# Attention and layer-norm phase: Vector-engine placement of the output-weight splits, and the last half-tile's gain and shift moved from GpSimd to Vector

A Trainium2 kernel in raw Bass, reviewed for correctness before it was run.

## The reference

~~~python
import numpy as np
import jax
import jax.numpy as jnp
def _softmax(x, axis=-1):
    return jax.nn.softmax(x, axis=axis)
def _gelu(x):
    return jax.nn.gelu(x, approximate=True)
def _silu(x):
    return jax.nn.silu(x)
def _sigmoid(x):
    return jax.nn.sigmoid(x)
def _layernorm(x, axis=-1, eps=1e-05):
    m = jnp.mean(x, axis=axis, keepdims=True)
    v = jnp.var(x, axis=axis, keepdims=True)
    return (x - m) / jnp.sqrt(v + eps)
def _scatter_add(tgt, idx, src, axis=0):
    return tgt.at[idx].add(src)
def _segment_sum(src, seg, n):
    return jax.ops.segment_sum(src, seg, n)
kernel_name = 'mk_xattn_seq_d2_seqx_r4_de951d'
def setup_inputs(seed: int=0):
    np.random.seed(seed)
    _w = jnp.asarray
    def _rec_inputs():
        import jax
        import jax.numpy as jnp
        _rk = jax.random.key(seed)
        x = -0.000125 + 0.9999 * jax.random.normal(jax.random.fold_in(_rk, 1), (4, 512, 1024), jnp.float32)
        _lenS = 512 - jax.random.randint(jax.random.fold_in(_rk, 7), (4,), 0, max(1, 512 // 4) + 1, jnp.int32)
        _lenS2 = 64 - jax.random.randint(jax.random.fold_in(_rk, 8), (4,), 0, max(1, 64 // 4) + 1, jnp.int32)
        _ctx_4096P = jax.random.normal(jax.random.fold_in(_rk, 11), (4, 16, 1024), jnp.float32)
        _ctx_4096c = jax.random.dirichlet(jax.random.fold_in(_rk, 511), 0.3 * jnp.ones((16,), jnp.float32), (4, 64))
        _ctx_4096t = jnp.einsum('bsk,bkd->bsd', _ctx_4096c, _ctx_4096P)
        _ctx_4096t = _ctx_4096t * jax.lax.rsqrt(jnp.mean(jnp.square(_ctx_4096t)) + 1e-12) * 0.953939
        ctx_4096 = 3.56107e-06 + 0.0156241 * (_ctx_4096t + 0.3 * jax.random.normal(jax.random.fold_in(_rk, 611), (4, 64, 1024), jnp.float32))
        _validS = jnp.arange(512)[None, :] < _lenS[:, None]
        _validS2 = jnp.arange(64)[None, :] < _lenS2[:, None]
        _causal = jnp.tril(jnp.ones((512, 512), dtype=bool))
        mask_BxS2_ik0 = jnp.where(jnp.broadcast_to(_validS2[:, :], (4, 64)), 0, 1).astype(jnp.int32)
        return (x, ctx_4096, mask_BxS2_ik0)
    x, ctx_4096, mask_BxS2_ik0 = _rec_inputs()
    def _L0_xattn_setup():
        import jax, jax.numpy as jnp
        import numpy as np
        R = 64
        SCALING = 32.0 / R
        key = jax.random.key(seed)
        k1, k2, k3, k4 = jax.random.split(key, 4)
        B, S, H, NA, NB = (4, 512, 1024, 4, 8)
        x = jax.random.normal(k1, (B, S, H), dtype=jnp.float32)
        lora_A = jax.random.normal(k2, (NA, R, H), dtype=jnp.float32) * (1.0 / np.sqrt(H))
        lora_B = jax.random.normal(k3, (NB, H, R), dtype=jnp.float32) * (1.0 / np.sqrt(R))
        router_W = jax.random.normal(k4, (NB, H), dtype=jnp.float32) * (1.0 / np.sqrt(H))
        router_b = jnp.zeros((NB,), dtype=jnp.float32)
        return {'x': x, 'lora_A': lora_A, 'lora_B': lora_B, 'router_W': router_W, 'router_b': router_b}
    _L0_xattn_all = _L0_xattn_setup()
    _L0_xattn_in = {k: v for k, v in _L0_xattn_all.items() if k in ('lora_B', 'router_W', 'router_b')}
    del _L0_xattn_all
    def _L1_xattn_setup():
        import jax, jax.numpy as jnp
        import numpy as np
        H = 1024
        NH = 32
        HD = H // NH
        key = jax.random.key(seed)
        ks = jax.random.split(key, 12)
        B, L, V = (2, 256, 256)
        s = 1.0 / np.sqrt(H)
        return {'hidden_states': jax.random.normal(ks[0], (B, L, H), jnp.float32), 'vision_features': jax.random.normal(ks[1], (B, V, H), jnp.float32), 'attention_mask': jax.random.randint(ks[2], (B, V), 0, 2, jnp.int32), 'Wq': jax.random.normal(ks[3], (H, H), jnp.float32) * s, 'bq': jnp.zeros((H,), jnp.float32), 'Wk': jax.random.normal(ks[4], (H, H), jnp.float32) * s, 'bk': jnp.zeros((H,), jnp.float32), 'Wv': jax.random.normal(ks[5], (H, H), jnp.float32) * s, 'bv': jnp.zeros((H,), jnp.float32), 'Wo': jax.random.normal(ks[6], (H, H), jnp.float32) * s, 'bo': jnp.zeros((H,), jnp.float32), 'ln_g': jnp.ones((H,), jnp.float32), 'ln_b': jnp.zeros((H,), jnp.float32)}
    _L1_xattn_all = _L1_xattn_setup()
    _L1_xattn_in = {k: v for k, v in _L1_xattn_all.items() if k in ('Wq', 'bq', 'Wk', 'bk', 'Wv', 'bv', 'Wo', 'bo', 'ln_g', 'ln_b')}
    del _L1_xattn_all
    return {'x': x, 'ctx_4096': ctx_4096, 'mask_BxS2_ik0': mask_BxS2_ik0, 'L0_xattn_lora_B': _L0_xattn_in['lora_B'], 'L0_xattn_router_W': _L0_xattn_in['router_W'], 'L0_xattn_router_b': _L0_xattn_in['router_b'], 'L1_xattn_Wq': _L1_xattn_in['Wq'], 'L1_xattn_bq': _L1_xattn_in['bq'], 'L1_xattn_Wk': _L1_xattn_in['Wk'], 'L1_xattn_bk': _L1_xattn_in['bk'], 'L1_xattn_Wv': _L1_xattn_in['Wv'], 'L1_xattn_bv': _L1_xattn_in['bv'], 'L1_xattn_Wo': _L1_xattn_in['Wo'], 'L1_xattn_bo': _L1_xattn_in['bo'], 'L1_xattn_ln_g': _L1_xattn_in['ln_g'], 'L1_xattn_ln_b': _L1_xattn_in['ln_b']}
def reference(x, ctx_4096, mask_BxS2_ik0, L0_xattn_lora_B, L0_xattn_router_W, L0_xattn_router_b, L1_xattn_Wq, L1_xattn_bq, L1_xattn_Wk, L1_xattn_bk, L1_xattn_Wv, L1_xattn_bv, L1_xattn_Wo, L1_xattn_bo, L1_xattn_ln_g, L1_xattn_ln_b):
    import jax
    import jax.numpy as jnp
    def _L0_xattn_ref(x, lora_A, lora_B, router_W, router_b):
        import jax, jax.numpy as jnp
        import numpy as np
        R = 64
        SCALING = 32.0 / R
        logits = jnp.einsum('bsh,nh->bsn', x, router_W) + router_b
        w = jax.nn.softmax(logits, axis=-1)
        a_sum = jnp.einsum('bsh,arh->bsr', x, lora_A)
        y = jnp.einsum('bsr,nhr->bsnh', a_sum, lora_B)
        upd = jnp.einsum('bsn,bsnh->bsh', w, y)
        out = x + SCALING * upd
        return jnp.nan_to_num(out, nan=0.0, posinf=10000.0, neginf=-10000.0)
    def _L1_xattn_ref(hidden_states, vision_features, attention_mask, Wq, bq, Wk, bk, Wv, bv, Wo, bo, ln_g, ln_b):
        import jax, jax.numpy as jnp
        import numpy as np
        H = 1024
        NH = 32
        HD = H // NH
        B, L, _ = hidden_states.shape
        Vn = vision_features.shape[1]
        Q = (hidden_states @ Wq.T + bq).reshape(B, L, NH, HD)
        K = (vision_features @ Wk.T + bk).reshape(B, Vn, NH, HD)
        Vv = (vision_features @ Wv.T + bv).reshape(B, Vn, NH, HD)
        scores = jnp.einsum('blhd,bvhd->bhlv', Q, K) / np.sqrt(HD).astype(np.float32)
        mask = (attention_mask != 0)[:, None, None, :]
        scores = jnp.where(mask, scores, -jnp.inf)
        attn = jax.nn.softmax(scores, axis=-1)
        ctx = jnp.einsum('bhlv,bvhd->blhd', attn, Vv).reshape(B, L, H)
        attn_out = ctx @ Wo.T + bo
        x = hidden_states + attn_out
        mu = jnp.mean(x, axis=-1, keepdims=True)
        var = jnp.mean(jnp.square(x - mu), axis=-1, keepdims=True)
        return (x - mu) / jnp.sqrt(var + 1e-05) * ln_g + ln_b
    x = _L0_xattn_ref(x, ctx_4096, L0_xattn_lora_B, L0_xattn_router_W, L0_xattn_router_b)
    x = _L1_xattn_ref(x, ctx_4096, mask_BxS2_ik0, L1_xattn_Wq, L1_xattn_bq, L1_xattn_Wk, L1_xattn_bk, L1_xattn_Wv, L1_xattn_bv, L1_xattn_Wo, L1_xattn_bo, L1_xattn_ln_g, L1_xattn_ln_b)
    return x
_drawn_inputs = setup_inputs
def setup_inputs(seed=0):
    import zlib
    import numpy as np
    out = dict(_drawn_inputs(seed))
    spreads = {'L0_xattn_router_b': (0.0, 0.567),
     'L1_xattn_bq': (0.0, 0.8),
     'L1_xattn_bk': (0.0, 0.8),
     'L1_xattn_bv': (0.0, 0.1),
     'L1_xattn_bo': (0.0, 0.1),
     'L1_xattn_ln_g': (1.0, 0.2),
     'L1_xattn_ln_b': (0.0, 0.1)}
    factors = {'L1_xattn_Wq': 8.0, 'L1_xattn_Wk': 8.0, 'L1_xattn_Wv': 6.226}
    for name, (base, spread) in spreads.items():
        noise = np.random.default_rng([zlib.crc32(name.encode()), seed]).standard_normal(out[name].shape)
        drawn = base * np.exp(spread * noise) if base else spread * noise
        out[name] = jnp.asarray(drawn.astype(out[name].dtype))
    for name, factor in factors.items():
        out[name] = (out[name] * factor).astype(out[name].dtype)
    return out
~~~

## The kernel before

This version passed the check below.

Parts that the change does not touch are left out, as marked.

~~~python
from contextlib import ExitStack
import concourse.bass as bass
from concourse import mybir
F32 = mybir.dt.float32
F32R = mybir.dt.float32r
I32 = mybir.dt.int32
U8 = mybir.dt.uint8
ALU = mybir.AluOpType
ACT = mybir.ActivationFunctionType
AX_X = mybir.AxisListType.X
P = 128
NB = 4
TOK = 512
H = 1024
KC = H // P
U = 256
UB = TOK // U
TU = U // P
CB = UB * KC
NH = 32
HD = H // NH
HPC = P // HD
V = 64
R = 64
NR = 8
RC = NR * R // P
LOG = R + NR
SCALE = float(HD) ** -0.5
LORA_SCALE = 32.0 / R
FAR = 3.0e38
ACT_HEADS = 4
EXPS = ACT_HEADS + 1
EPS = 1e-5
REGION_3 = max(2 * KC * U + 2 * RC * U + 6 * U + 2 * U // 4, 4 * TU * HPC * V + 8 * U + 8 * U + 4 * U + 2 * KC * V)
REGION_4 = max(4 * U + 2 * NR * R + KC * LOG + 8 * P * TU + H + NR + TU * (R + 2 * NR + 3) + 64, 2 * H)
def live(i, n, per):
    return n < per and (not isinstance(i, int) or i * per + n >= 0)
def wait(eng, sem, value):
    if not isinstance(value, int) or value > 0:
        eng.wait_ge(sem, value)
def xattn_kernel(nc, xT, ctxT, mask, BT, rWT, rb, WqT, bq, WkT, bk, WvT, bv, WoT, bo, ln_g, ln_b, out):
# ... lines 42 to 45 left out
    hn_d = nc.dram_tensor("h_rows", (NB, UB, U, H), F32, kind="Internal").ap()
    q_d = nc.dram_tensor("q_cols", (NB, UB, KC // 2, P, 2 * U), F32, kind="Internal").ap()
    k_d = nc.dram_tensor("keys", (NB, P, KC, V), F32, kind="Internal").ap()
    v_d = nc.dram_tensor("values", (NB * V, H), F32, kind="Internal").ap()
# ... lines 50 to 54 left out
    with ExitStack() as ctx:
        def sb(name, shape, dt=F32, stack=ctx):
            return stack.enter_context(nc.sbuf_tensor(name, shape, dt))
        def sem(name):
            return ctx.enter_context(nc.semaphore(name))
# ... lines 60 to 74 left out
        HK = KC // 2
# ... lines 76 to 126 left out
        with ExitStack() as s:
            g_b = sb("g_b", [P, H], F32, s)
            lb_b = sb("lb_b", [P, H], F32, s)
        sb("region4", [P, REGION_4], F32)
        with ExitStack() as s:
            stage = [sb(f"stage{k}", [P, H], F32, s) for k in range(4)]
        z_sb = [sb(f"z_sb{k}", [P, H]) for k in range(4)]
        k_sb = [sb(f"k_sb{k}", [P, NB * V]) for k in range(2)]
        v_sb = sb("v_sb", [P, H // 2])
        s_min = [sb(f"s_min{k}", [P, TU * HPC]) for k in range(2)]
        s_sum = [sb(f"s_sum{k}", [P, TU * HPC]) for k in range(2)]
        s_inv = [sb(f"s_inv{k}", [P, TU * HPC]) for k in range(2)]
        mask_b = sb("mask_b", [P, V])
        stats = sb("stats", [P, 2, 6])
        mv = sb("mv", [P, 2])
        log_var = sb("log_var", [P, 1])
        guess = sb("guess", [P, 1])
        nudge = sb("nudge", [P, 1])
        rstd = sb("rstd", [P, 1])
        offset = sb("offset", [P, 1])
        ps = ctx.enter_context(nc.psum_tensor("ps", [P, 8, 512], F32))
        ps_al = ps[:, 0, 0:TU * LOG].rearrange("p (t n) -> p t n", t=TU)
        ps_u = [ps[:, 1, :], ps[:, 2, :]]
        ps_up = [ps[:, 3, 0:U], ps[:, 4, 0:U]]
        ps_hn = [ps[:, 5, 0:U], ps[:, 2, 0:U]]
        ps_q = [ps[:, 6, 0:U], ps[:, 7, 0:U]]
        ps_kv = [ps[:, 6, :], ps[:, 7, :]]
        ps_s = [ps[:, 0, :], ps[:, 1, :]]
        ps_t = [ps[:, 2, :].rearrange("p (g n) -> p g n", g=2), ps[:, 3, :].rearrange("p (g n) -> p g n", g=2)]
        ps_v = [ps[:, 4, 0:U], ps[:, 5, 0:U]]
        ps_o = [ps[:, 6, :], ps[:, 7, :]]
        ident_set, ident_ready = sem("ident_set"), sem("ident_ready")
        small_in, ctx_in, router_in = sem("small_in"), sem("ctx_in"), sem("router_in")
        wk_in, wv_in = [sem(f"wk_in{k}") for k in range(2)], [sem(f"wv_in{k}") for k in range(2)]
        k_stored, v_stored = [sem(f"k_stored{k}") for k in range(2)], sem("v_stored")
        stage_in = [sem(f"stage_in{k}") for k in range(4)]
        stage_hi, stage_lo = sem("stage_hi"), sem("stage_lo")
        x_in = [sem(f"x_in{u}") for u in range(2)]
        mask_step, a_step = sem("mask_step"), sem("a_step")
        k_mm, k_out, v_mm, v_out = sem("k_mm"), sem("k_out"), sem("v_mm"), sem("v_out")
        al_mm, route, route_exp = sem("al_mm"), sem("route"), sem("route_exp")
        u_ready, ut_mm, uhi_done, ulo_done = sem("u_ready"), sem("ut_mm"), sem("uhi_done"), sem("ulo_done")
        up_mm, t_ready, f_ready = sem("up_mm"), sem("t_ready"), sem("f_ready")
        sign_step, sign_ready, h_ready = sem("sign_step"), sem("sign_ready"), sem("h_ready")
        hhi_done, hlo_done = sem("hhi_done"), sem("hlo_done")
        hn_mm, hn_copied = sem("hn_mm"), sem("hn_copied")
        hn_stored = [sem(f"hn_stored{k}") for k in range(2)]
        q_mm, q_copied = sem("q_mm"), sem("q_copied")
        q_stored = [sem(f"q_stored{k}") for k in range(2)]
        v_zeroed = sem("v_zeroed")
        gain_in, zeroed, k_in, v_in = sem("gain_in"), sem("zeroed"), sem("k_in"), sem("v_in")
        khi_done, klo_done, vhi_done, vlo_done = sem("khi_done"), sem("klo_done"), sem("vhi_done"), sem("vlo_done")
        mask_set = sem("mask_set")
        q_in = [sem(f"q_in{k}") for k in range(2)]
        qhi_done, qlo_done = sem("qhi_done"), sem("qlo_done")
        s_mm, s_scaled, min_done = sem("s_mm"), sem("s_scaled"), sem("min_done")
        exp_done, inv_done, p_ready = sem("exp_done"), sem("inv_done"), sem("p_ready")
        sub_done, sum_done = sem("sub_done"), sem("sum_done")
        pt_mm, phi_done, plo_done = sem("pt_mm"), sem("phi_done"), sem("plo_done")
        pv_mm, chi_done, clo_done = sem("pv_mm"), sem("chi_done"), sem("clo_done")
        o_mm, z_ready, bn_done, ag_done = sem("o_mm"), sem("z_ready"), sem("bn_done"), sem("ag_done")
        log_done, guess_done, nudge_done = sem("log_done"), sem("guess_done"), sem("nudge_done")
        rstd_done, offset_done, norm_done = sem("rstd_done"), sem("offset_done"), sem("norm_done")
        gain_done, out_ready = sem("gain_done"), sem("out_ready")
        res_in = [sem(f"res_in{k}") for k in range(4)]
        out_stored = [sem(f"out_stored{k}") for k in range(4)]
        ALL = NB * CB
        def phase_a_over(eng):
            for k in range(2):
                eng.wait_ge(q_stored[k], 16 * ALL // 4)
                eng.wait_ge(hn_stored[k], 16 * ALL // 4)
        UNIT_A = ["route", "q0", "rows", "q1", "expand", "q2", "u0", "u1", "q3", "u2", "q4", "u3", "u4", "q5", "u5",
                  "q6", "u6", "u7", "flush", "q7"]
        KEYS_VALUES = ((0, 1), (2,), (3,), (4, 5), (6,), (7,), (8,), (9, 10, 11))
        def run_unit_a(i, p, stages):
            for what in UNIT_A:
                if what[0] == "q":
                    if live(i, p - 1, UB):
                        stages["query"](i, KC * (p - 1) + int(what[1]))
                    else:
                        for group in KEYS_VALUES[int(what[1])]:
                            stages["project"](group)
                elif what == "rows":
                    if live(i, p - 1, UB):
                        stages[what](i, p - 1)
                elif what[0] == "u":
                    stages["update"](i, KC * p + int(what[1]))
                else:
                    stages[what](i, p)
        def run_phase_a(eng, stages):
            for p in range(UB):
                run_unit_a(0, p, stages)
            with eng.Fori(1, NB) as i:
                for p in range(UB):
                    run_unit_a(i, p, stages)
            stages["rows"](NB - 1, UB - 1)
        def run_phase_b(eng, step, last_query):
            for i in range(2):
                for m in range(CB):
                    step(i, m)
                    if i == 0 and m < KC:
                        last_query(m)
            with eng.Fori(2, NB) as i:
                for m in range(CB):
                    step(i, m)
            for m in range(CB, 2 * CB + 6):
                step(NB - 1, m)
        PLACE = (("k", 1, 0), ("k", 3, 1), ("v", 4, 0), ("v", 6, 1))
        WO_LOADS = (5, 6, 8, 9)
        WO_SPLITS = (4, 5, 7, 8, 10, 11, 13, 14)
        def part_of(b_part, w_part, n):
            if n < RC:
                return b_part[:, n:n + 1, :]
            if n < RC + KC:
                return w_part[:, n - RC:n - RC + 1, :]
            half, pair = (n - RC - KC) // 4, (n - RC - KC) % 4
            return w_part[:, 2 * pair:2 * pair + 2, half * (H // 2):(half + 1) * (H // 2)]
        def staged(n):
            return stage[n % 4][:].rearrange("p (a n) -> p a n", a=2 if n >= RC + KC else 1)
        def output_group(m):
            p, c = m // KC, m % KC
# ... lines 248 to 250 left out
        def _(sp):
# ... lines 252 to 341 left out
            def load_res(i, n):
                wait(sp, out_stored[n % 4], 16 * (i + n // 4))
                sp.dma_start(z_sb[n % 4][:], hn_tiles[4 * i + n]).then_inc(res_in[n % 4], 16)
            def store_out(i, n):
                wait(sp, out_ready, 8 * i + 2 * n + 2)
                sp.dma_start(out_v[4 * i + n], z_sb[n % 4][:]).then_inc(out_stored[n % 4], 16)
            def step(i, m):
                p, c = m // KC, m % KC
                if isinstance(i, int) and i == 0:
                    if m == 0:
                        load_q(i, 0)
                    if m % 2 == 0 and m + 2 < CB:
                        load_q(i, m + 2)
                elif c % 2 == 0 and live(i, m, CB):
                    load_q(i, m)
                if m == 0:
                    load_kv(i)
                if isinstance(i, int) and i == 0:
                    if m in WO_LOADS:
                        load_weight(RC + KC + 4 + WO_LOADS.index(m))
                    if m == 9:
                        phase_a_over(sp)
                        sp.dma_start(g_b[:], ln_g.unsqueeze(0).to_broadcast([P, H])).then_inc(gain_in, 16)
                        sp.dma_start(lb_b[:], ln_b.unsqueeze(0).to_broadcast([P, H])).then_inc(gain_in, 16)
                    if m == 12:
                        sp.wait_ge(stage_lo, RC + KC + 5)
                if isinstance(i, int) and i == 1 and m == 0:
                    sp.wait_ge(stage_lo, RC + 2 * KC)
                for at, load, n in ((4, True, 2 * (p - 1)), (0, True, 2 * (p - 2) + 1),
                                    (1, False, 2 * (p - 3)), (5, False, 2 * (p - 3) + 1)):
                    if c == at and live(i, n, 4):
                        (load_res if load else store_out)(i, n)
            def last_query(m):
# ... lines 375 to 380 left out
        def _(pe):
            def three(dst, pairs, first=True, last=True):
                n = len(pairs)
                for j, (lh, ll, rh, rl) in enumerate(pairs):
                    pe.matmul(dst, lh, rh, start=(first and j == 0), stop=False)
                    pe.matmul(dst, lh, rl, start=False, stop=False)
                    mm = pe.matmul(dst, ll, rh, start=False, stop=(last and j == n - 1))
                return mm
            def a_and_logits(i, p):
# ... lines 390 to 437 left out
            def expand(i, p):
                u_transposed(i, p)
                if isinstance(i, int) and i == 0:
                    pe.wait_ge(stage_lo, RC)
            def query_in_turn(i, m):
                if isinstance(i, int) and i == 0 and m == 0:
                    pe.wait_ge(stage_lo, RC + KC)
                    pe.wait_ge(v_out, 4)
                query(i, m)
            def project(n):
                if n < KC:
                    if n >= 2:
                        pe.wait_ge(k_out, n - 1)
                    for k in range(KC):
                        if n == 0 and k % HK == 0:
                            pe.wait_ge(wk_in[k // HK], 16)
                        mm = pe.matmul(ps_kv[n % 2][:, 0:NB * V], wk_raw[k // HK][:, k % HK, n * P:(n + 1) * P],
                                       ctx_t[:, k, :], start=(k == 0), stop=(k == KC - 1))
                    mm.then_inc(k_mm, 1)
                else:
# ... lines 458 to 462 left out
                    for k in range(KC):
                        if n == KC and k % HK == 0:
                            pe.wait_ge(wv_in[k // HK], 16)
                        mm = pe.matmul(ps_kv[n % 2], ctx_t[:, k, t * P:(t + 1) * P],
# ... lines 467 to 511 left out
            def step(i, m):
# ... lines 513 to 517 left out
                if live(i, group, 8):
                    if isinstance(i, int) and 8 * i + group < 2 and part == 0:
                        pe.wait_ge(stage_lo, RC + KC + 4 * (8 * i + group + 1))
                    projection(i, group, part)
# ... lines 522 to 525 left out
        def _(dve):
            dve.wait_ge(ctx_in, 16)
            for n in range(3):
                if n >= 1:
                    dve.wait_ge(a_step, n)
                dve.tensor_tensor(a_rhs[:, :, 0:R], ctx_t[:, :, 0:R] if n == 0 else a_rhs[:, :, 0:R],
                                  ctx_t[:, :, (n + 1) * R:(n + 2) * R], ALU.add).then_inc(a_step, 1)
            def split_low(n):
                dve.wait_ge(stage_hi, n + 1)
                dve.tensor_tensor(part_of(b_lo, w_lo, n), staged(n), part_of(b_hi, w_hi, n), ALU.subtract).then_inc(stage_lo, 1)
            def mask_addend():
# ... lines 537 to 539 left out
                dve.wait_ge(mask_step, 1)
                dve.tensor_reduce(n_set[:], mask_f[:], AX_X, ALU.add).then_inc(mask_step, 1)
                dve.wait_ge(mask_step, 2)
                dve.reciprocal(n_inv[:], n_set[:]).then_inc(mask_step, 1)
                dve.tensor_scalar(flat, mask_i[:], 0.0, FAR, ALU.is_equal, ALU.mult).then_inc(mask_step, 1)
                dve.wait_ge(mask_step, 4)
                dve.tensor_scalar(n_set[:], n_inv[:], 0.0, None, ALU.mult).then_inc(mask_step, 1)
                dve.wait_ge(mask_step, 5)
                dve.tensor_tensor(mask_f[:], mask_f[:], n_set[:].unsqueeze(2).to_broadcast([P, NB, V]), ALU.add).then_inc(mask_step, 1)
            def router(i, p):
                done = 7 * (UB * i + p)
                bc = [P, TU, NR]
                wait(dve, al_mm, UB * i + p + 1)
                wait(dve, u_ready, TU * (UB * i + p))
                dve.tensor_tensor(lg[:], ps_al[:, :, R:LOG], rb_b[:].unsqueeze(1).to_broadcast(bc), ALU.add).then_inc(route, 1)
                dve.tensor_copy(a_sb[:], ps_al[:, :, 0:R]).then_inc(route, 1)
                wait(dve, route, done + 2)
# ... lines 557 to 559 left out
                wait(dve, route_exp, UB * i + p + 1)
                dve.tensor_reduce(lg_sum[:], lg[:], AX_X, ALU.add).then_inc(route, 1)
                wait(dve, route, done + 5)
                dve.reciprocal(lg_inv[:], lg_sum[:]).then_inc(route, 1)
                wait(dve, route, done + 6)
                dve.tensor_tensor(w_sb[:], lg[:], lg_inv[:].unsqueeze(2).to_broadcast(bc), ALU.mult).then_inc(route, 1)
                if isinstance(i, int) and i == 0 and p == 0:
                    for n in range(RC):
                        split_low(n)
            def u_low(i, p):
                for t in range(TU):
                    wait(dve, uhi_done, TU * (UB * i + p) + t + 1)
                    cols = slice(t * P, (t + 1) * P)
                    dve.tensor_tensor(u_lo[:, :, cols], ps_u[t].rearrange("p (j n) -> p j n", j=RC),
                                      u_hi[:, :, cols], ALU.subtract).then_inc(ulo_done, 1)
                if isinstance(i, int) and i == 0 and p == 0:
                    mask_addend()
            def add_x(i, m):
# ... lines 578 to 581 left out
                dve.scalar_tensor_tensor(t_sb[c % 2][:], ps_up[c % 2], LORA_SCALE, x_sb[u][:, c, :],
                                         ALU.mult, ALU.add).then_inc(t_ready, 1)
                wait(dve, t_ready, i * CB + m + 1)
                dve.tensor_scalar(pos[c % 2][:], t_sb[c % 2][:], 0.0, 1e4, ALU.is_gt, ALU.mult).then_inc(sign_step, 1)
                dve.tensor_scalar(neg[c % 2][:], t_sb[c % 2][:], 0.0, -1e4, ALU.is_lt, ALU.mult).then_inc(sign_step, 1)
                dve.tensor_scalar(finite[c % 2][:], t_sb[c % 2][:], 0.0, 0.0, ALU.mult, ALU.is_equal).then_inc(f_ready, 1)
            def keep_finite(i, m):
                dve.wait_ge(a_step, 3)
# ... lines 590 to 596 left out
            def copy_h_rows(i, m):
# ... lines 598 to 600 left out
                dve.tensor_tensor(hn_sb[c // 2 % 2][:, :, P * (c % 2):P * (c % 2) + P],
                                  ps_hn[c % 2].rearrange("p (t n) -> p t n", t=TU),
                                  bo_b[:, c * P:(c + 1) * P].unsqueeze(1).to_broadcast([P, TU, P]), ALU.add).then_inc(hn_copied, 1)
            def update(i, m):
                c = m % KC
# ... lines 606 to 620 left out
            def copy_values(n):
                if n == KC:
                    for k in range(HK):
                        split_low(RC + k)
                if n >= KC:
                    dve.wait_ge(v_mm, n - KC + 1)
# ... lines 627 to 629 left out
                if n == KC + 3:
                    for k in range(HK, KC):
                        split_low(RC + k)
            dve.wait_ge(router_in, 32)
            run_phase_a(dve, {"project": copy_values, "route": router, "expand": u_low, "update": update, "query": lambda i, m: None,
# ... lines 635 to 655 left out
            def scale_and_min(i, m):
# ... lines 657 to 660 left out
                dve.scalar_tensor_tensor(s_sb[c % 4][:], ps_s[c % 2].rearrange("p (h v) -> p h v", v=V), -SCALE,
                                         mask_b[:].unsqueeze(1).to_broadcast([P, TU * HPC, V]),
                                         ALU.mult, ALU.add).then_inc(s_scaled, 1)
                wait(dve, s_scaled, i * CB + m + 1)
                wait(dve, exp_done, EXPS * (i * CB + m - 1))
                dve.tensor_reduce(s_min[c % 2][:], s_sb[c % 4][:], AX_X, ALU.min).then_inc(min_done, 1)
            def inverse(i, m):
                c = m % KC
                wait(dve, exp_done, EXPS * (i * CB + m + 1))
                dve.tensor_reduce(s_sum[c % 2][:, ACT_HEADS:], s_sb[c % 4][:, ACT_HEADS:, :], AX_X, ALU.add).then_inc(sum_done, 1)
                wait(dve, sum_done, i * CB + m + 1)
                wait(dve, p_ready, i * CB + m - 1)
                dve.reciprocal(s_inv[m % 2][:], s_sum[m % 2][:]).then_inc(inv_done, 1)
            def p_low(i, m):
                wait(dve, phi_done, i * CB + m + 1)
                dve.tensor_tensor(p_lo[m % 2][:], ps_t[m % 2], p_hi[m % 2][:], ALU.subtract).then_inc(plo_done, 1)
            def ctx_low(i, m):
                c, u = m % KC, (m // KC) % UB
                wait(dve, chi_done, i * CB + m + 1)
                dve.scalar_tensor_tensor(act_lo[u][:, c, :], ps_v[c % 2], bv_c[:, c:c + 1], act_hi[u][:, c, :],
                                         ALU.add, ALU.subtract).then_inc(clo_done, 1)
            def residual(i, n):
                t, half = n // 2, n % 2
                z = z_sb[t % 4][:, half * 512:(half + 1) * 512]
                wait(dve, o_mm, 8 * i + n + 1)
                wait(dve, res_in[t % 4], 16 * (i + t // 4 + 1))
                dve.tensor_tensor(z, ps_o[half], z, ALU.add).then_inc(z_ready, 1)
                wait(dve, z_ready, 8 * i + n + 1)
                if half == 0:
                    wait(dve, offset_done, 4 * i + t)
                dve.bn_stats(stats[:, half, :], z).then_inc(bn_done, 1)
            def moments(i, n):
                dve.wait_ge(mask_step, 6)
                wait(dve, bn_done, 8 * i + 2 * n + 2)
                dve.bn_aggr(mv[:], stats[:].rearrange("p a b -> p (a b)")).then_inc(ag_done, 1)
            def newton(i, n):
                wait(dve, guess_done, 4 * i + n + 1)
                dve.tensor_scalar(nudge[:], mv[:, 1:2], EPS, guess[:, 0:1], ALU.add, ALU.mult).then_inc(nudge_done, 1)
                wait(dve, nudge_done, 12 * i + 3 * n + 1)
                dve.tensor_scalar(nudge[:], nudge[:], guess[:, 0:1], -0.5, ALU.mult, ALU.mult).then_inc(nudge_done, 1)
                wait(dve, nudge_done, 12 * i + 3 * n + 2)
                dve.tensor_scalar(nudge[:], nudge[:], 1.5, None, ALU.add).then_inc(nudge_done, 1)
                wait(dve, nudge_done, 12 * i + 3 * n + 3)
                wait(dve, norm_done, 4 * i + n)
                dve.tensor_tensor(rstd[:], nudge[:], guess[:], ALU.mult).then_inc(rstd_done, 1)
                wait(dve, rstd_done, 4 * i + n + 1)
                dve.tensor_scalar(offset[:], mv[:, 0:1], rstd[:, 0:1], -1.0, ALU.mult, ALU.mult).then_inc(offset_done, 1)
            def step(i, m):
                p, c = m // KC, m % KC
                if live(i, m - 2, CB):
                    scale_and_min(i, m - 2)
                if m == 1:
                    set_mask(i)
                for place, at, half in PLACE:
                    if m == at:
                        (k_low if place == "k" else v_low)(i, half)
                if live(i, m - 3, CB):
                    inverse(i, m - 3)
                if live(i, m - 7, CB):
                    ctx_low(i, m - 7)
                if live(i, m - 5, CB):
                    p_low(i, m - 5)
                if isinstance(i, int) and i == 0 and m in WO_SPLITS:
                    split_low(RC + KC + WO_SPLITS.index(m))
                if c % 2 == 0 and live(i, 4 * (p - 2) + c // 2, 8):
                    residual(i, 4 * (p - 2) + c // 2)
                for at, stage_, n in ((2, moments, 2 * (p - 2)), (3, newton, 2 * (p - 2)),
                                      (6, moments, 2 * (p - 2) + 1), (7, newton, 2 * (p - 2) + 1)):
                    if c == at and live(i, n, 4):
                        stage_(i, n)
            run_phase_b(dve, step, lambda m: None)
        @block.scalar
        def _(act):
            act.preload_act_table_set("natural_log_exp_and_others")
            def split_high(n):
                act.wait_ge(stage_in[n % 4], 16 * (n // 4 + 1))
                act.activation(part_of(b_hi, w_hi, n), staged(n), ACT.Copy).then_inc(stage_hi, 1)
            def router_exp(i, p):
                wait(act, route, 7 * (UB * i + p) + 4)
                act.activation(lg[:], lg[:], ACT.Exp).then_inc(route_exp, 1)
                if isinstance(i, int) and i == 0 and p == 0:
                    for n in range(RC):
                        split_high(n)
            def u_high(i, p):
                wait(act, up_mm, i * CB + KC * p)
                for t in range(TU):
                    wait(act, ut_mm, TU * (UB * i + p) + t + 1)
                    act.activation(u_hi[:, :, t * P:(t + 1) * P], ps_u[t].rearrange("p (j n) -> p j n", j=RC),
                                   ACT.Copy).then_inc(uhi_done, 1)
            def h_high(i, m):
                wait(act, h_ready, i * CB + m + 1)
                wait(act, q_mm, i * CB + KC * (m // KC - 1))
                act.activation(act_hi[m // KC][:, m % KC, :], h_t[m % 4][:], ACT.Copy).then_inc(hhi_done, 1)
            def copy_q(i, m):
                c = m % KC
                wait(act, q_mm, i * CB + m + 1)
                wait(act, q_stored[c // 2 % 2], i * 64 + 32 * (m // KC) + 16 * (c // 4))
                act.activation(q_sb[c // 2 % 2][:, c % 2, :], ps_q[c % 2], ACT.Identity, bias=bq_c[:, c:c + 1]).then_inc(q_copied, 1)
            def update(i, m):
                if m % KC >= 1:
                    h_high(i, m - 1)
            def flush(i, p):
                h_high(i, KC * p + KC - 1)
            def copy_keys(n):
                if n < KC:
                    if n == 0:
                        act.wait_ge(small_in, 80)
                    act.wait_ge(k_mm, n + 1)
                    if n >= 2:
                        act.wait_ge(k_stored[n % 2], 16 * (n // 2))
                    act.activation(k_sb[n % 2][:], ps_kv[n % 2][:, 0:NB * V], ACT.Identity, bias=bk_c[:, n:n + 1]).then_inc(k_out, 1)
                if n == KC:
                    act.wait_ge(k_mm, KC)
                    for k in range(HK):
                        split_high(RC + k)
                if n == KC + 3:
                    act.wait_ge(v_mm, 4)
                    for k in range(HK, KC):
                        split_high(RC + k)
            run_phase_a(act, {"project": copy_keys, "route": router_exp, "expand": u_high, "update": update, "query": copy_q, "flush": flush,
                              "rows": lambda i, p: None})
            act.wait_ge(up_mm, ALL)
            def k_high(i, half):
                cs = slice(4 * half, 4 * half + 4)
                if isinstance(i, int) and i == 0:
                    act.wait_ge(zeroed, 2)
                wait(act, k_in, 16 * i + 16)
                wait(act, s_mm, i * CB - 4 + 4 * half)
                for j in range(HPC):
                    rows, cols = slice(HD * j, HD * j + HD), slice(V * j, V * j + V)
                    act.activation(kbd_hi[rows, cs, cols], k_b[rows, cs, :], ACT.Copy).then_inc(khi_done, 1)
            def v_high(i, half):
                cs = slice(4 * half, 4 * half + 4)
                if isinstance(i, int) and i == 0:
                    act.wait_ge(v_zeroed, 2)
                wait(act, v_in, 32 * i + 32)
# ... lines 797 to 831 left out
            def normalise(i, n):
                z = z_sb[n % 4]
                wait(act, offset_done, 4 * i + n + 1)
                act.activation(z[:], z[:], ACT.Identity, bias=offset[:, 0:1], scale=rstd[:, 0:1]).then_inc(norm_done, 1)
            def step(i, m):
                p, c = m // KC, m % KC
# ... lines 838 to 846 left out
                if live(i, m - 2, CB):
                    exponential(i, m - 2)
                if isinstance(i, int) and i == 0 and m in WO_SPLITS:
                    k = WO_SPLITS.index(m)
                    act.wait_ge(q_mm, ALL - 4 if k < 4 else ALL)
                    split_high(RC + KC + k)
                for at, stage_, n in ((2, inverse_deviation, 2 * (p - 2)), (4, normalise, 2 * (p - 2)),
                                      (6, inverse_deviation, 2 * (p - 2) + 1), (0, normalise, 2 * (p - 3) + 1)):
                    if c == at and live(i, n, 4):
                        stage_(i, n)
            run_phase_b(act, step, lambda m: copy_q(NB - 1, KC * (UB - 1) + m))
        @block.gpsimd
        def _(pool):
            pool.memset(ident[:], 0.0).then_inc(ident_set, 1)
            pool.memset(eps_c[:], EPS).then_inc(ident_set, 1)
            pool.wait_ge(ident_set, 2)
            pool.affine_select(out=ident[:], in_=ident[:], compare_op=ALU.not_equal, fill=1.0, base=0,
                               pattern=[[-1, P]], channel_multiplier=1).then_inc(ident_ready, 1)
            def expand(i, p):
                for t in range(TU):
                    wait(pool, route, 7 * (UB * i + p) + 7)
                    wait(pool, ut_mm, TU * (UB * i + p) + t - 1)
                    pool.tensor_tensor(u_sb[t][:], a_sb[:, t, :].unsqueeze(1).to_broadcast([P, NR, R]),
                                       w_sb[:, t, :].unsqueeze(2).to_broadcast([P, NR, R]), ALU.mult).then_inc(u_ready, 1)
            def signs(i, m):
                wait(pool, sign_step, 2 * (i * CB + m) + 2)
                wait(pool, hn_mm, i * CB + m - 3)
                wait(pool, hlo_done, i * CB + m - 3)
                pool.tensor_tensor(h_t[m % 4][:], pos[m % 2][:], neg[m % 2][:], ALU.add).then_inc(sign_ready, 1)
            run_phase_a(pool, {"route": lambda i, p: None, "expand": expand, "update": signs,
                               "query": lambda i, m: None, "flush": lambda i, p: None,
                               "rows": lambda i, p: None, "project": lambda n: None})
            pool.wait_ge(up_mm, ALL)
            for z in (kbd_hi, kbd_lo):
                pool.memset(z[:].bitcast(F32), 0.0).then_inc(zeroed, 1)
            def q_low(i, m):
                wait(pool, qhi_done, i * CB + m + 1)
                pool.tensor_tensor(q_lo[m % 4][:], q_raw[m % KC // 2 % 2][:, m % 2, :], q_hi[m % 4][:],
                                   ALU.subtract).then_inc(qlo_done, 1)
            def normalise_p(i, m):
                wait(pool, inv_done, i * CB + m + 1)
                pool.tensor_tensor(s_sb[m % 4][:], s_sb[m % 4][:],
                                   s_inv[m % 2][:].unsqueeze(2).to_broadcast([P, TU * HPC, V]), ALU.mult).then_inc(p_ready, 1)
            def subtract_min(i, m):
                rest = s_sb[m % 4][:, ACT_HEADS:, :]
                wait(pool, min_done, i * CB + m + 1)
                pool.tensor_tensor(rest, rest, s_min[m % 2][:, ACT_HEADS:].unsqueeze(2).to_broadcast(
                    [P, TU * HPC - ACT_HEADS, V]), ALU.subtract).then_inc(sub_done, 1)
            def gain(i, n, half):
                cols = slice(half * 512, (half + 1) * 512)
                if isinstance(i, int) and 4 * i + n == 0 and half == 0:
                    pool.wait_ge(gain_in, 32)
                wait(pool, norm_done, 4 * i + n + 1)
                pool.tensor_tensor(z_sb[n % 4][:, cols], z_sb[n % 4][:, cols], g_b[:, cols], ALU.mult).then_inc(gain_done, 1)
            def shift(i, n, half):
                cols = slice(half * 512, (half + 1) * 512)
                wait(pool, gain_done, 8 * i + 2 * n + half + 1)
                pool.tensor_tensor(z_sb[n % 4][:, cols], z_sb[n % 4][:, cols], lb_b[:, cols], ALU.add).then_inc(out_ready, 1)
            def step(i, m):
                p, c = m // KC, m % KC
                if live(i, m, CB):
                    q_low(i, m)
                if live(i, m - 2, CB):
                    subtract_min(i, m - 2)
                if live(i, m - 3, CB):
                    normalise_p(i, m - 3)
                for at, stage_, n, half in (
                        (5, gain, 2 * (p - 2), 0), (6, gain, 2 * (p - 2), 1),
                        (7, shift, 2 * (p - 2), 0), (0, shift, 2 * (p - 3), 1),
                        (1, gain, 2 * (p - 3) + 1, 0), (2, gain, 2 * (p - 3) + 1, 1),
                        (3, shift, 2 * (p - 3) + 1, 0), (4, shift, 2 * (p - 3) + 1, 1)):
                    if c == at and live(i, n, 4):
                        stage_(i, n, half)
            run_phase_b(pool, step, lambda m: None)
def kernel(x, ctx_4096, mask_BxS2_ik0, L0_xattn_lora_B, L0_xattn_router_W, L0_xattn_router_b, L1_xattn_Wq, L1_xattn_bq,
           L1_xattn_Wk, L1_xattn_bk, L1_xattn_Wv, L1_xattn_bv, L1_xattn_Wo, L1_xattn_bo, L1_xattn_ln_g, L1_xattn_ln_b):
    import numpy as np
    import concourse.bacc as bacc
    from concourse.bass_utils import run_bass_kernel_spmd
    def lay(a, *axes):
        a = np.asarray(a)
        return np.ascontiguousarray(a.transpose(axes) if axes else a)
    def columns(a):
        return lay(np.asarray(a).reshape(KC, P), 1, 0)
    arrays = {
        "xT": lay(x, 0, 2, 1),
        "ctxT": lay(np.asarray(ctx_4096).reshape(NB * V, H), 1, 0),
        "mask": lay(mask_BxS2_ik0),
        "BT": lay(np.asarray(L0_xattn_lora_B), 0, 2, 1).reshape(NR * R, H),
        "rWT": lay(L0_xattn_router_W, 1, 0), "rb": lay(L0_xattn_router_b),
        "WqT": lay(L1_xattn_Wq, 1, 0), "bq": columns(L1_xattn_bq),
        "WkT": lay(L1_xattn_Wk, 1, 0), "bk": columns(L1_xattn_bk),
        "WvT": lay(L1_xattn_Wv, 1, 0), "bv": columns(L1_xattn_bv),
        "WoT": lay(L1_xattn_Wo, 1, 0), "bo": lay(L1_xattn_bo),
        "ln_g": lay(L1_xattn_ln_g), "ln_b": lay(L1_xattn_ln_b),
    }
    nc = bacc.Bacc("TRN2", target_bir_lowering=False, num_devices=1)
    args = [nc.dram_tensor(n, a.shape, mybir.dt.from_np(a.dtype), kind="ExternalInput").ap() for n, a in arrays.items()]
    out = nc.dram_tensor("out", (NB, TOK, H), F32, kind="ExternalOutput").ap()
    xattn_kernel(nc, *args, out)
    r = run_bass_kernel_spmd(nc, [arrays], core_ids=[0])
    return r.results[0]["out"]
~~~

## The change

The change trims waiting in the second phase. On the Vector engine, each low-part split of the output weight now comes one step after the Scalar engine's high-part split, so the in-order Vector queue is less likely to stall on `stage_hi` ahead of attention work. At the end, the final output tile's gain and shift are divided. GpSimd keeps columns 0 to 511, and the by then idle Vector engine does columns 512 to 1023, so both halves finish together and the last store starts sooner.

~~~diff
--- before.py
+++ after.py
@@ -186,9 +186,9 @@
         pv_mm, chi_done, clo_done = sem("pv_mm"), sem("chi_done"), sem("clo_done")
         o_mm, z_ready, bn_done, ag_done = sem("o_mm"), sem("z_ready"), sem("bn_done"), sem("ag_done")
         log_done, guess_done, nudge_done = sem("log_done"), sem("guess_done"), sem("nudge_done")
         rstd_done, offset_done, norm_done = sem("rstd_done"), sem("offset_done"), sem("norm_done")
-        gain_done, out_ready = sem("gain_done"), sem("out_ready")
+        gain_done, out_ready, last_gain = sem("gain_done"), sem("out_ready"), sem("last_gain")
         res_in = [sem(f"res_in{k}") for k in range(4)]
         out_stored = [sem(f"out_stored{k}") for k in range(4)]
         ALL = NB * CB
         def phase_a_over(eng):
@@ -715,21 +715,26 @@
                     if m == at:
                         (k_low if place == "k" else v_low)(i, half)
                 if live(i, m - 3, CB):
                     inverse(i, m - 3)
+                if isinstance(i, int) and i == 0 and m - 1 in WO_SPLITS:
+                    split_low(RC + KC + WO_SPLITS.index(m - 1))
                 if live(i, m - 7, CB):
                     ctx_low(i, m - 7)
                 if live(i, m - 5, CB):
                     p_low(i, m - 5)
-                if isinstance(i, int) and i == 0 and m in WO_SPLITS:
-                    split_low(RC + KC + WO_SPLITS.index(m))
                 if c % 2 == 0 and live(i, 4 * (p - 2) + c // 2, 8):
                     residual(i, 4 * (p - 2) + c // 2)
                 for at, stage_, n in ((2, moments, 2 * (p - 2)), (3, newton, 2 * (p - 2)),
                                       (6, moments, 2 * (p - 2) + 1), (7, newton, 2 * (p - 2) + 1)):
                     if c == at and live(i, n, 4):
                         stage_(i, n)
             run_phase_b(dve, step, lambda m: None)
+            z = z_sb[3][:, H // 2:]
+            dve.wait_ge(norm_done, 4 * NB)
+            dve.tensor_tensor(z, z, g_b[:, H // 2:], ALU.mult).then_inc(last_gain, 1)
+            dve.wait_ge(last_gain, 1)
+            dve.tensor_tensor(z, z, lb_b[:, H // 2:], ALU.add).then_inc(out_ready, 1)
         @block.scalar
         def _(act):
             act.preload_act_table_set("natural_log_exp_and_others")
             def split_high(n):
@@ -914,8 +919,10 @@
                         (5, gain, 2 * (p - 2), 0), (6, gain, 2 * (p - 2), 1),
                         (7, shift, 2 * (p - 2), 0), (0, shift, 2 * (p - 3), 1),
                         (1, gain, 2 * (p - 3) + 1, 0), (2, gain, 2 * (p - 3) + 1, 1),
                         (3, shift, 2 * (p - 3) + 1, 0), (4, shift, 2 * (p - 3) + 1, 1)):
+                    if isinstance(i, int) and (i, n, half) == (NB - 1, 3, 1):
+                        continue
                     if c == at and live(i, n, 4):
                         stage_(i, n, half)
             run_phase_b(pool, step, lambda m: None)
 def kernel(x, ctx_4096, mask_BxS2_ik0, L0_xattn_lora_B, L0_xattn_router_W, L0_xattn_router_b, L1_xattn_Wq, L1_xattn_bq,
~~~

## The check

The check is the build for the chip, then a run in the instruction-level simulator with its race detector on. The run must end, and the outputs must be finite and agree with the reference within bounds. The ways it can end:

A. it passes
B. a data race: two accesses to the same memory (SBUF, PSUM or DRAM) that nothing orders, a PSUM bank conflict among them
C. a semaphore race: a wait that different increments can meet, or an increment or clear that is not ordered with a wait and can change what the wait sees
D. deadlock or hang: instructions wait on each other for ever, whether the build finds the cycle, the simulator stops, or the run times out
E. NaN or inf turns up in an output or on the way
F. wrong values: finite, but they differ from the reference by more than the check allows
G. a read of memory that was never written or still holds another tile's data, or an access out of bounds
H. the build refuses the kernel: no space, an operand or instruction that the hardware rules do not allow, or a check of the builder such as low-precision accumulation
I. the chip stops the program with an error

## The review, before the run

**Tail: `out_ready` now has two producers.** This is the riskiest place. Before the change only GpSimd incremented `out_ready`, in program order, so a count named exact half-tiles. Now GpSimd gives 31 increments and Vector gives one, from `dve.tensor_tensor(z, z, lb_b[:, H // 2:], ALU.add).then_inc(out_ready, 1)`.

SP waits with `wait(sp, out_ready, 8 * i + 2 * n + 2)`. For i=3 the thresholds are 26, 28, 30 and 32. The 32 is sound, because only all 31 + 1 increments reach it. The other three are sound only if Vector's increment cannot come before them.

What holds Vector's increment back is `dve.wait_ge(norm_done, 4 * NB)`, then `last_gain`. The sixteenth `norm_done` is ACT's `normalise(3, 3)`. That needs `offset_done` 16, hence `newton(3, 3)`, `residual(3, 6)` and `residual(3, 7)`, hence `o_mm` and `res_in[3]`. SP issues `load_res(3, 3)` at m=24, after `out_stored[3]` reached 48, so batch 2's tile 3 is stored and 24 increments are certain.

Nothing in the chain needs GpSimd's work on tiles 0, 1 or 2 of batch 3. ACT's `normalise` does not wait for `gain_done` or `out_ready`. GpSimd's last attention duty, `normalise_p`, is at m=18, before all of these gains. SP reaches the three waits at m=25, 29 and 33, after that load, and only issues stores from there on.

Take threshold 30, for `z_sb[2]`. GpSimd may have finished `shift(3, 2, 0)`, giving 29, with `shift(3, 2, 1)` still writing columns 512 to 1023. Vector's increment for tile 3 makes 30, and SP stores `z_sb[2]` with half 1 unfinished. In the intended order the thirtieth increment is GpSimd's. Two different increments can meet the wait, and no semaphore orders them.

In likely timing Vector comes later, since two projection groups separate `normalise(3, 2)` from `normalise(3, 3)`. The values would then be right, but that is timing and not an order. The Trainium skill's architecture overview says engines run in parallel and synchronise only through semaphores. The race detector should object to the semaphore. The author did keep `gain_done` free of a second producer by adding `last_gain`; `out_ready` did not get the same care.

**Other tail checks, found safe.**
- The `continue` skips only (3, 3, 1), GpSimd's gain at m=34 and shift at m=36. The loop's non-int `i` is excluded and never reaches n=3.
- `gain_done` now totals 31; the largest wait, `shift(3, 3, 0)`, is 24+6+0+1 = 31.
- `z_sb[3]`: GpSimd touches columns 0:512 and Vector 512:1024, both after `norm_done` 16. The final store waits for 32.
- `g_b` and `lb_b`: Vector has no `gain_in` wait of its own. GpSimd waits 32, then `out_ready`, SP's store, `out_stored`, `load_res`, `res_in` and `residual` carry the order to Vector.
- Vector's read after write is guarded by `last_gain`. Both SBUF inputs start at partition 0.

**Moved splits.** Vector steps become 5, 6, 8, 9, 11, 12, 14 and 15, all below CB=16, so all eight run in order.
- Each needs ACT's split from the step before, which needs no later Vector work, so no cycle arises there.
- SP's m=12 wait for 17 is met at Vector step 11. Its i=1, m=0 wait for 20 is met at step 15, whose q was loaded by SP step 12.
- `load_weight` at SP steps 5, 6, 8 and 9 depends on Vector's splits in the same-numbered steps, assuming the omitted stage-reuse wait; q for those steps was requested earlier.
- PE's 16 and 20 are still met, at Vector steps 9 and 15.
- `stage` shares space with `z_sb`, and the same `stage_lo` waits protect it.

**Numerics and initialisation.** The arithmetic and operand order are unchanged, and no new buffer is read.

Least trusted: Vector's final `out_ready` increment against SP's waits for 26, 28 and 30.

A 9%, B 8%, C 78%, D 2%, E 0.5%, F 1%, G 0.5%, H 0.5%, I 0.5%.
Forecast: C.

## The result

The version failed with a semaphore race.

~~~text
SemaphoreRace: DVE (I-6174) increments semaphore 188:out_ready from 30 to 31 and is not ordered after SP (I-563)'s wait for it >= 26, which can be met by Pool (I-8251) (incremented it to 25), Pool (I-8253) (incremented it to 26) and also by Pool (I-8251) (incremented it to 25) and this update: on hardware the wait may pass after either.
~~~

## The repair

A later version passed the same check. Against the failing version:

~~~diff
--- before.py
+++ after.py
@@ -181,19 +181,19 @@
         qhi_done, qlo_done = sem("qhi_done"), sem("qlo_done")
         s_mm, s_scaled, min_done = sem("s_mm"), sem("s_scaled"), sem("min_done")
         exp_done, inv_done, p_ready = sem("exp_done"), sem("inv_done"), sem("p_ready")
         sub_done, sum_done = sem("sub_done"), sem("sum_done")
         pt_mm, phi_done, plo_done = sem("pt_mm"), sem("phi_done"), sem("plo_done")
         pv_mm, chi_done, clo_done = sem("pv_mm"), sem("chi_done"), sem("clo_done")
         o_mm, z_ready, bn_done, ag_done = sem("o_mm"), sem("z_ready"), sem("bn_done"), sem("ag_done")
         log_done, guess_done, nudge_done = sem("log_done"), sem("guess_done"), sem("nudge_done")
         rstd_done, offset_done, norm_done = sem("rstd_done"), sem("offset_done"), sem("norm_done")
-        gain_done, out_ready, last_gain = sem("gain_done"), sem("out_ready"), sem("last_gain")
+        gain_done, out_ready, last_half = sem("gain_done"), sem("out_ready"), sem("last_half")
         res_in = [sem(f"res_in{k}") for k in range(4)]
         out_stored = [sem(f"out_stored{k}") for k in range(4)]
         ALL = NB * CB
         def phase_a_over(eng):
             for k in range(2):
                 eng.wait_ge(q_stored[k], 16 * ALL // 4)
                 eng.wait_ge(hn_stored[k], 16 * ALL // 4)
         UNIT_A = ["route", "q0", "rows", "q1", "expand", "q2", "u0", "u1", "q3", "u2", "q4", "u3", "u4", "q5", "u5",
                   "q6", "u6", "u7", "flush", "q7"]
@@ -337,19 +337,23 @@
                     sp.dma_start(v_b[64 * s:64 * s + 64, :, :, :].rearrange("p c g d -> p (c g) d"), v_heads[i, s]).then_inc(v_in, 16)
             def load_q(i, m):
                 p, g = m // KC, (m % KC) // 2
                 wait(sp, qlo_done, i * CB + m - 2)
                 sp.dma_start(q_raw[g % 2][:].rearrange("p a n -> p (a n)"), q_d[i, p, g]).then_inc(q_in[g % 2], 16)
             def load_res(i, n):
                 wait(sp, out_stored[n % 4], 16 * (i + n // 4))
                 sp.dma_start(z_sb[n % 4][:], hn_tiles[4 * i + n]).then_inc(res_in[n % 4], 16)
             def store_out(i, n):
-                wait(sp, out_ready, 8 * i + 2 * n + 2)
+                if isinstance(i, int) and (i, n) == (NB - 1, 3):
+                    sp.wait_ge(out_ready, 8 * NB - 1)
+                    sp.wait_ge(last_half, 2)
+                else:
+                    wait(sp, out_ready, 8 * i + 2 * n + 2)
                 sp.dma_start(out_v[4 * i + n], z_sb[n % 4][:]).then_inc(out_stored[n % 4], 16)
             def step(i, m):
                 p, c = m // KC, m % KC
                 if isinstance(i, int) and i == 0:
                     if m == 0:
                         load_q(i, 0)
                     if m % 2 == 0 and m + 2 < CB:
                         load_q(i, m + 2)
                 elif c % 2 == 0 and live(i, m, CB):
@@ -725,21 +729,21 @@
                 if c % 2 == 0 and live(i, 4 * (p - 2) + c // 2, 8):
                     residual(i, 4 * (p - 2) + c // 2)
                 for at, stage_, n in ((2, moments, 2 * (p - 2)), (3, newton, 2 * (p - 2)),
                                       (6, moments, 2 * (p - 2) + 1), (7, newton, 2 * (p - 2) + 1)):
                     if c == at and live(i, n, 4):
                         stage_(i, n)
             run_phase_b(dve, step, lambda m: None)
             z = z_sb[3][:, H // 2:]
             dve.wait_ge(norm_done, 4 * NB)
-            dve.tensor_tensor(z, z, g_b[:, H // 2:], ALU.mult).then_inc(last_gain, 1)
-            dve.wait_ge(last_gain, 1)
-            dve.tensor_tensor(z, z, lb_b[:, H // 2:], ALU.add).then_inc(out_ready, 1)
+            dve.tensor_tensor(z, z, g_b[:, H // 2:], ALU.mult).then_inc(last_half, 1)
+            dve.wait_ge(last_half, 1)
+            dve.tensor_tensor(z, z, lb_b[:, H // 2:], ALU.add).then_inc(last_half, 1)
         @block.scalar
         def _(act):
             act.preload_act_table_set("natural_log_exp_and_others")
             def split_high(n):
                 act.wait_ge(stage_in[n % 4], 16 * (n // 4 + 1))
                 act.activation(part_of(b_hi, w_hi, n), staged(n), ACT.Copy).then_inc(stage_hi, 1)
             def router_exp(i, p):
                 wait(act, route, 7 * (UB * i + p) + 4)
                 act.activation(lg[:], lg[:], ACT.Exp).then_inc(route_exp, 1)
~~~

## Which parts matter

Each of these was run through the same check:

- the repair without its part at lines 346 to 346 (from `wait(sp, out_ready, 8 * i + 2 * n + 2)`) of the failing version: deadlocked ("DeadlockException: Deadlock detected! / simulate(): machine quiescent with 5 timeline(s) still parked — deadlock: /   core 0 I-569: parked on SemWait { wait: SyncWait { sync_type: semaphore, id: 188, ant_name: Some("out_ready"), wait_mode: sem_ge_imm, wait_value: Some(32), wait_reg: None }, receive_overhead_ns: 0 }")

## Why

**The lines.** `out_ready` counts finished half-tiles, and SP reads the count as a place in GpSimd's sequence: `wait(sp, out_ready, 8 * i + 2 * n + 2)`. That reading holds while one engine, in program order, makes every increment. The change drops GpSimd's last gain and shift with `(i, n, half) == (NB - 1, 3, 1)` and `continue`. It gives that increment to Vector: `dve.tensor_tensor(z, z, lb_b[:, H // 2:], ALU.add).then_inc(out_ready, 1)`. The total is still 32, as 31 from GpSimd and one from Vector, but the order is lost.

**The arithmetic.** For i=3 SP waits for 26, 28, 30 and 32, at m=25, 29, 33 and 37. The first is `store_out(3, 0)`. The count of 24 is certain by then, because `load_res(3, 3)` at m=24 waits for `out_stored[3]` to reach 48, and the store of batch 2's tile 3 had waited for 24. Increments 25 and 26 should be GpSimd's `shift(3, 0, 0)` and `shift(3, 0, 1)`.

Beyond its place in Vector's own queue, Vector's increment waits only for `norm_done` 16 and its own `last_gain`. In the printed code, `normalise(3, 3)` goes back through `newton(3, 3)` and `residual` to `res_in[3]`, hence to SP's step m=24. It does not go back to anything SP does after the wait at m=25. So GpSimd's 25th increment plus Vector's one can also make 26, with `z_sb[0]`'s second half unfinished. That is the message: Pool's 25 and 26, or Pool's 25 "and also" this update.

In the simulated order Vector raised the count "from 30 to 31". GpSimd had therefore already made 30 of its 31 increments, the whole of tiles 0 to 2, and only `shift(3, 3, 0)` was left. The waits for 26, 28 and 30 could all be met properly in that run. The complaint is about missing order, not about a store seen to go wrong. The waits for 28 and 30 have the same defect by the code; the tool names only 26.

**The repair.** Vector's final add now increments `last_half` instead of `out_ready`. That line removes the fault: `out_ready` has one producer again, so each count names the same half-tile in every run. `store_out` must follow. For `(NB - 1, 3)` it waits for `8 * NB - 1`, which is 31 and GpSimd's full total, and then for `last_half` 2.

`last_half` is itself safe. Vector makes both increments, the second comes after its own wait for 1, and SP waits for the full total.

The run of the repair without the `store_out` part decides what that part is for. Nothing raised `out_ready` to 32, and an instruction stayed parked on `wait_value: Some(32)`. So that part supplies the replacement order for the last store, while moving the increment is what ends the race. This is a cure and not a silencing, since the last store still waits for both halves and the earlier stores wait for GpSimd's own counts only.

**Not at fault.** Renaming `last_gain` is only a name. The moved `split_low` call, the `continue` and the split of the last tile's columns stay as they were in the version that passed.

**Not settled.** Only the first complaint is shown, so whether the tool would also name 28 and 30 is not run. How far GpSimd can fall behind Vector in real timing is not shown either.

## On a chip

It could do harm: if GpSimd lags, Vector's increment completes SP's count early, and SP stores a tile of `z_sb` whose second half has not yet had its shift, which gives wrong output with no error. This rests on the code and on the Trainium skill's architecture overview, which says that engines run in parallel and synchronise only through semaphores. The simulated order was harmless for these waits, and a chip run was not run.

## The review in hindsight

The review named the cause and chose the right letter. The deciding step was to count producers first ("31 increments and Vector gives one") and then to test each threshold apart from the total: 32 is sound, the others only if Vector's increment cannot come first. It then traced what holds that increment back, as far as `load_res(3, 3)` at m=24, and found that SP's waits at m=25, 29 and 33 lie after that point.

It worked its example at 30, where the two orders are closest in time, while the tool reported 26; the review had listed 26 beside it, so this is no error. Its guess that "in likely timing Vector comes later" agrees with the tool's count of 30 at Vector's increment. It also refused to take that timing for an order, which kept it from choosing A or F.

## What to carry to other kernels

When work moves from one engine to another, look at every semaphore the moved instruction increments and at every wait on it, not only the wait for the full total. An intermediate threshold names a definite piece of work only if the same increments make it up in every run; check that a second producer's increment cannot come early enough to stand in for one that a wait counts, or give it a semaphore of its own. When an increment moves away, lower the waits that counted it and add a wait on the semaphore it moved to: the run without that part of the repair stayed parked on 32 for ever.
